# A change to a kernel

A Trainium2 kernel in raw Bass. Each change is traced through the code before it is run; then its result is given, and at the end why.

## The kernel

This version passes the check below.

~~~python
from contextlib import ExitStack
import concourse.bass as bass
from concourse import mybir
ALU = mybir.AluOpType
ACT = mybir.ActivationFunctionType
AX = mybir.AxisListType
F32 = mybir.dt.float32
BF16 = mybir.dt.bfloat16
I32 = mybir.dt.int32
P = 128
LN_EPS = 1e-5
MULT_FLOOR = 1e-7
PREFIX_FLOOR = 1e-7
LN_PREFIX_FLOOR = -16.11809565095832
RGLRU_C = 8.0
RSQRT_BITS = float(0x5F3759DF)
NEWTON_STEPS = 3
NEWTON_OPS = 3 * NEWTON_STEPS + 3
def sandwich_kernel(nc, x, a_param, ig_w, ig_b, ag_w, ag_b, gate_w, expert_bias,
                    w_up, w_down, shared_up, shared_down, out):
    B, T, D = x.shape
    H, BW, _ = ig_w.shape
    E, HID, _ = w_up.shape
    TOK = B * T
    NT = TOK // P
    GT = 4
    GW = GT * P
    NG = TOK // GW
    GPB = NG // B
    HT = E * HID // P
    SH = HID // 2
    NUP = HT + 2
    assert D == P and E * HID % P == 0 and NG == B * GPB and T == GPB * GW
    DOWN = []
    for j in range(HT):
        for e in range(E):
            lo, hi = max(0, e * HID - j * P), min(P, (e + 1) * HID - j * P)
            if lo < hi:
                DOWN.append((j, e, lo, hi))
    NBLK = len(DOWN)
    n_masked = sum((lo > 0) + (hi < P) for _, _, lo, hi in DOWN)
    UP_ORDER = [0, 1, 2, 3, HT, 4, 5, 6, HT + 1, *range(7, HT)]
    CHUNKS = [(0, 4), (4, 8), (8, 11), (11, NUP)]
    POOL_SQ = (1, 3, 4, 6, 7, 8, 9)
    POOL_SQ_0 = (1, 3, 4, 6, 8)
    SHARED = [k for k in range(NUP) if UP_ORDER[k] >= HT]
    def pool_squares(g):
        return POOL_SQ if g else POOL_SQ_0
    def n_pool(g):
        return sum(len(pool_squares(e)) for e in range(g + 1))
    NROUTER = 17
    NLN = 5
    ROUTE = [(0, 5), (5, 8), (8, 11), (11, NROUTER)]
    def ups_of(g, i):
        return [(g + 1, k) for k in range(*CHUNKS[i]) if g + 1 < NG]
    x_dram = x.rearrange("b (c p) d -> p (b c) d", p=P)
    out_dram = out.rearrange("b (c p) d -> p (b c) d", p=P)
    with ExitStack() as ctx:
        def sb(name, shape, dt=F32):
            return ctx.enter_context(nc.sbuf_tensor(name, shape, dt))
        def ps(name, shape, dt=F32):
            return ctx.enter_context(nc.psum_tensor(name, shape, dt))
        def sem(name):
            return ctx.enter_context(nc.semaphore(name))
        psT = ps("psT", [P, GT, P])
        psF = ps("psF", [P, 512])
        psU = ps("psU", [P, 2, 512])
        psZ = ps("psZ", [P, 2, E, P])
        logits = psF[:, P:2 * P].rearrange("p (t e) -> p t e", t=GT)[:, :, 0:E]
        ident = sb("ident", [P, P])
        identb = sb("identb", [P, P], BF16)
        wgx = sb("wgx", [P, P])
        wga = sb("wga", [P, P])
        gate_nat = sb("gate_nat", [E, P])
        gateT = sb("gateT", [P, E])
        ebias = sb("ebias", [P, E])
        rank = sb("rank", [P, E])
        gw_nat = sb("gw_nat", [P, 2, BW])
        head = sb("head", [P, H])
        cols = sb("cols", [P, 16])
        wup_nat = sb("wup_nat", [P, HT, P])
        wdn_nat = sb("wdn_nat", [P, E * HID])
        sup_nat = sb("sup_nat", [SH, 2, P])
        sdn_nat = sb("sdn_nat", [P, HID])
        wupT = sb("wupT", [P, HT, P], BF16)
        rows = sb("rows", [P, NBLK])
        wdT = sb("wdT", [P, NBLK, P], BF16)
        supT = sb("supT", [P, 2, SH])
        sdnT = sb("sdnT", [SH, 2, P])
        x_tok = sb("x_tok", [P, NT, P])
        xn_tok = sb("xn_tok", [P, 2, GT, P])
        xn3_tok = sb("xn3_tok", [P, 2, GT, P])
        xT = sb("xT", [P, NG, GW])
        gx = sb("gx", [P, NG, GW])
        la = sb("la", [P, B, T])
        mu = sb("mu", [P, NG, GW])
        Ls = sb("Ls", [P, T])
        qs = sb("qs", [P, B, T])
        hT = sb("hT", [P, 2, GW])
        x3T = sb("x3T", [P, 2, GW])
        x3b = sb("x3b", [P, 2, GW], BF16)
        gb = sb("gb", [P, 2, HT, GW], BF16)
        hs = sb("hs", [SH, 2, 2, GW])
        zs = sb("zs", [P, 2, E, P], BF16)
        fs = sb("fs", [P, 2, GT, P])
        ob = sb("ob", [P, 2, GT, P])
        st = sb("st", [P, NT, 6])
        mv = sb("mv", [P, 4, NT, 2])
        lnv = sb("lnv", [P, 4, NT])
        rstd = sb("rstd", [P, 4, NT])
        nmr = sb("nmr", [P, 4, NT])
        vn = sb("vn", [P, 3, NT])
        yn = sb("yn", [P, 3, NT])
        rn = sb("rn", [P, 3, NT])
        kk = sb("kk", [P, NT])
        er = sb("er", [P, 2, GT, E])
        rt = sb("rt", [P, 12, GT, E])
        rm = sb("rm", [P, 4, GT])
        w2 = sb("w2", [P, NT, E])
        laf = la[:, :, :].rearrange("p b (g n) -> p (b g) n", n=GW)
        zeroc, epsc, onec, igb, agb, apar, sp4, sp8 = (cols[:, i:i + 1] for i in range(8))
        spt = cols[:, 8:13]
        s_x = [sem(f"s_xload{g}") for g in range(NG)]
        s_wg0 = sem("s_wg0")
        s_gates = sem("s_gates")
        s_wrt = sem("s_wrt")
        s_wup = sem("s_wup")
        s_wdn = sem("s_wdn")
        s_wsh = sem("s_wsh")
        s_id0 = sem("s_id0")
        s_id = sem("s_id")
        s_idb = sem("s_idb")
        s_const = sem("s_const")
        s_rank = sem("s_rank")
        s_sp = sem("s_sp")
        s_spd = sem("s_spd")
        s_wt = sem("s_wt")
        s_we = sem("s_we")
        s_rows = sem("s_rows")
        s_nw = [sem(f"s_nw{k}") for k in range(3)]
        s_lnm = sem("s_lnm")
        s_dv = sem("s_dv")
        s_rv = sem("s_rv")
        s_ln = sem("s_ln")
        s_st = [sem(f"s_st{k}") for k in range(4)]
        s_r = [sem(f"s_r{k}") for k in range(4)]
        s_nm = [sem(f"s_nm{k}") for k in range(4)]
        s_xn0 = sem("s_xn0")
        s_xn = sem("s_xn")
        s_xn3 = sem("s_xn3")
        s_xp = sem("s_xp")
        s_xT = sem("s_xT")
        s_z = sem("s_z")
        s_t = sem("s_t")
        s_ta = sem("s_ta")
        s_a2 = sem("s_a2")
        s_la = sem("s_la")
        s_u = sem("s_u")
        s_ym = sem("s_ym")
        s_m = sem("s_m")
        s_n = sem("s_n")
        s_L = sem("s_L")
        s_lq = sem("s_lq")
        s_q = sem("s_q")
        s_h = sem("s_h")
        s_hp = sem("s_hp")
        s_x2 = sem("s_x2")
        s_x3p = sem("s_x3p")
        s_x3 = sem("s_x3")
        s_x3b = sem("s_x3b")
        s_rt = sem("s_rlog")
        s_er = sem("s_er")
        s_w = sem("s_w")
        s_up = sem("s_up")
        s_relu = sem("s_relu")
        s_sqd = sem("s_sqd")
        s_sqp = sem("s_sqp")
        s_down = sem("s_down")
        s_zs = sem("s_zs")
        s_f = sem("s_f")
        s_fe = sem("s_fe")
        s_y = sem("s_y")
        s_yp = sem("s_yp")
        s_kk = sem("s_kk")
        s_wgb = sem("s_wgb")
        s_o2 = sem("s_o2")
        s_out = [sem(f"s_out{k}") for k in range(2)]
        block = ctx.enter_context(nc.Block())
        def hidden(g, j):
            return gb[:, g % 2, j, :] if j < HT else hs[:, g % 2, j - HT, :]
        def tiles(g):
            return slice(g * GT, (g + 1) * GT)
        PREP = [("small", 0, 5), ("up", 0, 4), ("up", 4, 8), ("up", 8, HT), ("down", 0, 4), ("down", 4, 8),
                ("down", 8, HT)]
        UPS_A, UPS_B, UPS_C = range(0, 4), range(4, 6), range(6, NUP)
        psW = psF[:, :].rearrange("p (t d) -> p t d", d=P)
        @block.sync
        def _(sp):
            for g in range(NG):
                sp.dma_start(x_tok[:, tiles(g), :], x_dram[:, tiles(g), :]).then_inc(s_x[g], 16)
            sp.dma_start(wup_nat[:, :, :], w_up.rearrange("e h d -> (e h) d").rearrange("(j p) d -> p j d", p=P)
                         ).then_inc(s_wup, 16)
            sp.dma_start(wdn_nat[:, :].rearrange("d (e h) -> d e h", e=E), w_down.rearrange("e d h -> d e h")
                         ).then_inc(s_wdn, 16)
            sp.dma_start(sup_nat[:, :, :], shared_up.rearrange("(c p) d -> p c d", p=SH)).then_inc(s_wsh, 16)
            sp.dma_start(sdn_nat[:, :], shared_down).then_inc(s_wsh, 16)
            sp.dma_start(gate_nat[:, :], gate_w).then_inc(s_wrt, 16)
            sp.dma_start(ebias[:, :], expert_bias.rearrange("(o e) -> o e", o=1).broadcast_to([P, E])
                         ).then_inc(s_wrt, 16)
            for g in range(NG):
                sp.wait_ge(s_o2, g + 1)
                sp.dma_start(out_dram[:, tiles(g), :], ob[:, g % 2, :, :]).then_inc(s_out[g % 2], 16)
            for k in range(2):
                sp.wait_ge(s_out[k], 16 * NG // 2)
        @block.gpsimd
        def _(pool):
            nc.gpsimd.memset(head[:, :], 1.0).then_inc(s_wg0, 1)
            nc.gpsimd.memset(ident[:, :], 0.0).then_inc(s_id0, 1)
            pool.wait_ge(s_id0, 1)
            nc.gpsimd.affine_select(out=ident[:, :], in_=ident[:, :], compare_op=ALU.not_equal, fill=1.0, base=0,
                                    pattern=[[-1, P]], channel_multiplier=1).then_inc(s_id, 1)
            pool.wait_ge(s_wg0, 1)
            nc.gpsimd.affine_select(out=head[:, :], in_=head[:, :], compare_op=ALU.is_ge, fill=0.0, base=0,
                                    pattern=[[-BW, H]], channel_multiplier=1).then_inc(s_wg0, 1)
            pool.wait_ge(s_wg0, 2)
            nc.gpsimd.affine_select(out=head[:, :], in_=head[:, :], compare_op=ALU.is_ge, fill=0.0, base=BW - 1,
                                    pattern=[[BW, H]], channel_multiplier=-1).then_inc(s_wg0, 1)
            for e in range(E):
                nc.gpsimd.memset(rank[:, e:e + 1], float(E - e)).then_inc(s_rank, 1)
            nc.gpsimd.memset(rows[:, :], 1.0).then_inc(s_rows, 1)
            for n, (j, e, lo, hi) in enumerate(DOWN):
                if lo > 0:
                    pool.wait_ge(s_rows, 1)
                    nc.gpsimd.affine_select(out=rows[:, n:n + 1], in_=rows[:, n:n + 1], compare_op=ALU.is_ge,
                                            fill=0.0, base=-lo, pattern=[[0, 1]], channel_multiplier=1
                                            ).then_inc(s_rows, 1)
                if hi < P:
                    pool.wait_ge(s_rows, 1)
                    nc.gpsimd.affine_select(out=rows[:, n:n + 1], in_=rows[:, n:n + 1], compare_op=ALU.is_ge,
                                            fill=0.0, base=hi - 1, pattern=[[0, 1]], channel_multiplier=-1
                                            ).then_inc(s_rows, 1)
            def normalise(k, g, dst, done):
                pool.wait_ge(s_nm[k], g + 1)
                for i in range(GT):
                    t = g * GT + i
                    last = nc.gpsimd.tensor_scalar(dst[:, g % 2, i, :], x_tok[:, t, :], rstd[:, k, t:t + 1],
                                                   nmr[:, k, t:t + 1], ALU.mult, ALU.add)
                last.then_inc(done, 1)
            def gate_input(g):
                pool.wait_ge(s_u, g + 1)
                pool.wait_ge(s_m, g + 1)
                nc.gpsimd.tensor_tensor(gx[:, g, :], gx[:, g, :], mu[:, g, :], ALU.mult).then_inc(s_n, 1)
            def log_ratio(b):
                pool.wait_ge(s_L, b + 1)
                nc.gpsimd.tensor_tensor(qs[:, b, 1:T], Ls[:, 1:T], Ls[:, 0:T - 1], ALU.subtract).then_inc(s_lq, 1)
            for g in range(1, NG):
                if g == NLN:
                    for gg in range(GPB):
                        gate_input(gg)
                if g >= 2:
                    pool.wait_ge(s_xp, g - 1)
                normalise(0, g, xn_tok, s_xn)
            def squares(g, lo, hi):
                for k in pool_squares(g):
                    if lo <= k < hi:
                        pool.wait_ge(s_relu, NUP * g + k + 1)
                        v = hidden(g, UP_ORDER[k])
                        nc.gpsimd.tensor_tensor(v, v, v, ALU.mult).then_inc(s_sqp, 1)
            log_ratio(1)
            gate_input(GPB)
            squares(0, 0, NUP)
            log_ratio(2)
            for g in range(NG + 1):
                for i in range(GT):
                    c, d = g + 2, g - 1
                    if i == 2 and c < NG:
                        if c >= 2:
                            pool.wait_ge(s_x3p, c - 1)
                        normalise(2, c, xn3_tok, s_xn3)
                    if (g, i) == (2, 0):
                        log_ratio(3)
                    if i == 1 and g + 3 < NG:
                        gate_input(g + 3)
                    for e, k in ups_of(g, i):
                        if k in pool_squares(e):
                            pool.wait_ge(s_relu, NUP * e + k + 1)
                            v = hidden(e, UP_ORDER[k])
                            nc.gpsimd.tensor_tensor(v, v, v, ALU.mult).then_inc(s_sqp, 1)
                    if i == 3 and d >= 0:
                        pool.wait_ge(s_kk, d + 1)
                        pool.wait_ge(s_fe, GT * (d + 1))
                        for ii in range(2, GT):
                            u = d * GT + ii
                            v = fs[:, d % 2, ii, :]
                            last = nc.gpsimd.tensor_scalar(v, v, rstd[:, 3, u:u + 1], kk[:, u:u + 1],
                                                           ALU.mult, ALU.add)
                        last.then_inc(s_yp, 1)
                        pool.wait_ge(s_yp, d + 1)
                        pool.wait_ge(s_y, d + 1)
                        if d >= 2:
                            pool.wait_ge(s_out[d % 2], 16 * (d // 2))
                        nc.gpsimd.tensor_tensor(ob[:, d % 2, :, :], fs[:, d % 2, :, :], x_tok[:, tiles(d), :],
                                                ALU.add).then_inc(s_o2, 1)
        @block.scalar
        def _(act):
            nc.scalar.preload_act_table_set("natural_log_exp_and_others")
            act.dma_start(gw_nat[:, 0, :], ig_w.rearrange("h i j -> (h i) j")).then_inc(s_gates, 16)
            act.dma_start(gw_nat[:, 1, :], ag_w.rearrange("h i j -> (h i) j")).then_inc(s_gates, 16)
            act.dma_start(apar, a_param.rearrange("(d o) -> d o", o=1)).then_inc(s_gates, 16)
            act.dma_start(igb, ig_b.rearrange("h (j o) -> (h j) o", o=1)).then_inc(s_gates, 16)
            act.dma_start(agb, ag_b.rearrange("h (j o) -> (h j) o", o=1)).then_inc(s_gates, 16)
            lncount = [0]
            def inv_std(k, g):
                act.wait_ge(s_st[k], g + 1)
                nc.scalar.activation(lnv[:, k, tiles(g)], mv[:, k, tiles(g), 1], ACT.Ln, bias=epsc).then_inc(s_ln, 1)
                lncount[0] += 1
                act.wait_ge(s_ln, lncount[0])
                nc.scalar.activation(rstd[:, k, tiles(g)], lnv[:, k, tiles(g)], ACT.Exp,
                                     scale=-0.5).then_inc(s_r[k], 1)
            def evacuate(n):
                kind, lo, hi = PREP[n]
                act.wait_ge(s_wt, n + 1)
                src = psW
                if kind == "up":
                    nc.scalar.copy(wupT[:, lo:hi, :], src[:, 0:hi - lo, :]).then_inc(s_we, 1)
                elif kind == "down":
                    act.wait_ge(s_rows, 1 + n_masked)
                    for m, (j, e, _, _) in enumerate(DOWN):
                        if lo <= j < hi:
                            last = nc.scalar.activation(wdT[:, m, :], src[:, j - lo, :], ACT.Identity,
                                                        bias=zeroc, scale=rows[:, m:m + 1])
                    last.then_inc(s_we, 1)
                else:
                    nc.scalar.copy(supT[:, :, :], src[:, 0:2, 0:SH])
                    nc.scalar.copy(sdnT[:, :, :], src[0:SH, 2:4, :])
                    nc.scalar.copy(gateT[:, :], src[:, 0, SH:SH + E]).then_inc(s_we, 1)
            def copy_xT(g):
                act.wait_ge(s_xp, g + 1)
                nc.scalar.copy(xT[:, g, :], psU[:, g % 2, :]).then_inc(s_xT, 1)
            act.wait_ge(s_const, 1)
            inv_std(0, 0)
            inv_std(0, 1)
            act.wait_ge(s_gates, 16 * 5)
            nc.scalar.activation(spt[:, 0:1], apar, ACT.Abs).then_inc(s_sp, 1)
            act.wait_ge(s_sp, 1)
            nc.scalar.activation(spt[:, 1:2], spt[:, 0:1], ACT.Exp, scale=-1.0).then_inc(s_sp, 1)
            act.wait_ge(s_sp, 2)
            nc.scalar.activation(spt[:, 3:4], spt[:, 1:2], ACT.Ln, bias=onec).then_inc(s_sp, 1)
            inv_std(0, 2)
            copy_xT(0)
            inv_std(0, 3)
            copy_xT(1)
            inv_std(0, 4)
            act.wait_ge(s_spd, 5)
            nc.scalar.preload_act_table_set("exp_and_others")
            def gates(g):
                if 2 <= g + 1 < NG:
                    copy_xT(g + 1)
                act.wait_ge(s_z, g + 1)
                zx = psZ[:, g % 2, 0:4, :].rearrange("p e d -> p (e d)")
                za = psZ[:, g % 2, 4:8, :].rearrange("p e d -> p (e d)")
                nc.scalar.activation(laf[:, g, :], za, ACT.Tanh, bias=agb, scale=0.5).then_inc(s_ta, 1)
                nc.scalar.activation(gx[:, g, :], zx, ACT.Tanh, bias=igb, scale=0.5).then_inc(s_t, 1)
                act.wait_ge(s_ta, g + 1)
                nc.scalar.activation(mu[:, g, :], laf[:, g, :], ACT.Exp, bias=sp8, scale=sp8).then_inc(s_a2, 1)
            def multiplier(g):
                act.wait_ge(s_ym, g + 1)
                nc.scalar.activation(mu[:, g, :], mu[:, g, :], ACT.Ln, scale=-0.25).then_inc(s_lnm, 1)
                act.wait_ge(s_lnm, g + 1 - GPB)
                nc.scalar.activation(mu[:, g, :], mu[:, g, :], ACT.Exp, scale=0.5).then_inc(s_m, 1)
            def ratio(b):
                act.wait_ge(s_lq, b + 1)
                nc.scalar.activation(qs[:, b, 1:T], qs[:, b, 1:T], ACT.Exp).then_inc(s_q, 1)
            def relu(g, k):
                n = NUP * g + k
                act.wait_ge(s_up, n + 1)
                if g >= 2 and k == 0:
                    act.wait_ge(s_down, GT * (g - 1))
                if g >= 2 and k == SHARED[0]:
                    act.wait_ge(s_f, GT * (g - 1))
                rows = P if UP_ORDER[k] < HT else SH
                nc.scalar.activation(hidden(g, UP_ORDER[k]), psU[0:rows, n % 2, :], ACT.Relu).then_inc(s_relu, 1)
            def copy_x3(c):
                act.wait_ge(s_x3p, c + 1)
                if c >= 2:
                    act.wait_ge(s_up, NUP * (c - 1))
                flat = psT[:, :, :].rearrange("p t d -> p (t d)")
                nc.scalar.copy(x3T[:, c % 2, :], flat).then_inc(s_x3, 1)
                nc.scalar.copy(x3b[:, c % 2, :], flat).then_inc(s_x3b, 1)
            for g in range(GPB):
                gates(g)
                evacuate(g)
            nc.scalar.preload_act_table_set("sqrt_and_others")
            for g in range(GPB):
                act.wait_ge(s_ym, g + 1)
                nc.scalar.activation(mu[:, g, :], mu[:, g, :], ACT.Sqrt, scale=-0.25).then_inc(s_m, 1)
            nc.scalar.preload_act_table_set("exp_and_others")
            ratio(0)
            def exp_logits(c):
                act.wait_ge(s_rt, c + 1)
                if c >= 2:
                    act.wait_ge(s_w, c - 1)
                nc.scalar.activation(er[:, c % 2, :, :], logits, ACT.Exp, scale=-1.0).then_inc(s_er, 1)
            for q in range(GPB, NG):
                gates(q)
                if q == NG - 3:
                    copy_x3(0)
                if q < len(PREP) - 2:
                    evacuate(q)
                if q == NG - 2:
                    exp_logits(0)
            copy_x3(1)
            for k in UPS_A[:2]:
                relu(0, k)
            nc.scalar.preload_act_table_set("natural_log_exp_and_others")
            multiplier(GPB)
            ratio(1)
            for k in UPS_A[2:]:
                relu(0, k)
            for k in UPS_B:
                relu(0, k)
            for k in UPS_C:
                relu(0, k)
            exp_logits(1)
            for g in range(NG + 1):
                for i in range(GT):
                    t = GT * g + i
                    c, d = g + 2, g - 1
                    if i == 2 and c < NG:
                        inv_std(2, c)
                    if i == 2 and d >= 0:
                        inv_std(3, d)
                    ups = ups_of(g, i)
                    for e, k in ups[:2]:
                        relu(e, k)
                    if i == 0 and c < NG:
                        inv_std(1, c)
                    for e, k in ups[2:]:
                        relu(e, k)
                    if i == 3 and c < NG:
                        copy_x3(c)
                        act.wait_ge(s_rt, c + 1)
                    if 1 <= t <= NT:
                        u = t - 1
                        act.wait_ge(s_f, u + 1)
                        if u >= 2 * GT and u % GT == 0:
                            act.wait_ge(s_o2, u // GT - 1)
                        nc.scalar.copy(fs[:, (u // GT) % 2, u % GT, :], psF[:, 0:P]).then_inc(s_fe, 1)
                    if i == 3 and c < NG:
                        exp_logits(c)
                    if i == 0 and g + 3 < NG:
                        multiplier(g + 3)
                    if i == 1 and c % 2 == 1 and (c + 1) // 2 < B:
                        ratio((c + 1) // 2)
                    if i == 3 and d >= 0:
                        act.wait_ge(s_kk, d + 1)
                        for ii in range(2):
                            u = d * GT + ii
                            v = fs[:, d % 2, ii, :]
                            last = nc.scalar.activation(v, v, ACT.Identity, bias=kk[:, u:u + 1],
                                                        scale=rstd[:, 3, u:u + 1])
                        last.then_inc(s_y, 1)
        @block.tensor
        def _(pe):
            def prepare(n):
                kind, lo, hi = PREP[n]
                if n >= 1:
                    pe.wait_ge(s_we, n)
                dst = psW
                if kind == "up":
                    pe.wait_ge(s_wup, 16)
                    for j in range(lo, hi):
                        last = nc.tensor.transpose(dst[:, j - lo, :], wup_nat[:, j, :], ident[:, :])
                elif kind == "down":
                    pe.wait_ge(s_wdn, 16)
                    for j in range(lo, hi):
                        last = nc.tensor.transpose(dst[:, j - lo, :], wdn_nat[:, j * P:(j + 1) * P], ident[:, :])
                else:
                    pe.wait_ge(s_wsh, 32)
                    pe.wait_ge(s_wrt, 32)
                    for c in range(2):
                        nc.tensor.transpose(dst[:, c, 0:SH], sup_nat[:, c, :], ident[0:SH, 0:SH])
                        nc.tensor.transpose(dst[0:SH, 2 + c, :], sdn_nat[:, c * SH:(c + 1) * SH], ident[:, :])
                    last = nc.tensor.transpose(dst[:, 0, SH:SH + E], gate_nat[:, :], ident[0:E, 0:E])
                last.then_inc(s_wt, 1)
            def gates(g):
                pe.wait_ge(s_xT, g + 1)
                if g >= 2:
                    pe.wait_ge(s_t, g - 1)
                nc.tensor.matmul(psZ[:, g % 2, 0:4, :].rearrange("p e d -> p (e d)"), wgx[:, :], xT[:, g, :],
                                 start=True, stop=True)
                nc.tensor.matmul(psZ[:, g % 2, 4:8, :].rearrange("p e d -> p (e d)"), wga[:, :], xT[:, g, :],
                                 start=True, stop=True).then_inc(s_z, 1)
            def transpose_x(g):
                pe.wait_ge(s_xn if g else s_xn0, max(g, 1))
                if g >= 2:
                    pe.wait_ge(s_xT, g - 1)
                for i in range(GT):
                    last = nc.tensor.transpose(psU[:, g % 2, i * P:(i + 1) * P], xn_tok[:, g % 2, i, :], ident[:, :])
                last.then_inc(s_xp, 1)
            pe.wait_ge(s_id, 1)
            transpose_x(0)
            transpose_x(1)
            pe.wait_ge(s_wgb, 2)
            for g in range(GPB):
                gates(g)
                transpose_x(g + 2)
                prepare(g)
            def up(g, k):
                n = NUP * g + k
                if n == 0:
                    pe.wait_ge(s_we, PREP.index(("up", 8, HT)) + 1)
                if k == 0:
                    pe.wait_ge(s_x3b, g + 1)
                if n >= 2:
                    pe.wait_ge(s_relu, n - 1)
                else:
                    pe.wait_ge(s_xT, NG)
                j = UP_ORDER[k]
                if j < HT:
                    nc.tensor.matmul(psU[:, n % 2, :], wupT[:, j, :], x3b[:, g % 2, :],
                                     start=True, stop=True).then_inc(s_up, 1)
                else:
                    nc.tensor.matmul(psU[0:SH, n % 2, :], supT[:, j - HT, :], x3T[:, g % 2, :],
                                     start=True, stop=True).then_inc(s_up, 1)
            def down(t):
                g, i = divmod(t, GT)
                if i == 0:
                    pe.wait_ge(s_sqd, NUP * (g + 1) - n_pool(g))
                    pe.wait_ge(s_sqp, n_pool(g))
                if t >= 2:
                    pe.wait_ge(s_zs, t - 1)
                else:
                    pe.wait_ge(s_t, NG)
                if t == 0:
                    pe.wait_ge(s_we, len(PREP))
                m = 0
                started = set()
                while m < NBLK:
                    j, e, _, _ = DOWN[m]
                    both = m + 1 < NBLK and DOWN[m + 1][0] == j and DOWN[m + 1][1] // 4 == e // 4
                    c = 2 if both else 1
                    last = nc.tensor.matmul(psZ[:, t % 2, e:e + c, :].rearrange("p e d -> p (e d)"),
                                            gb[:, g % 2, j, i * P:(i + 1) * P],
                                            wdT[:, m:m + c, :].rearrange("p e d -> p (e d)"),
                                            start=e // 4 not in started, stop=m + c == NBLK, skip_group_check=True)
                    started.add(e // 4)
                    m += c
                last.then_inc(s_down, 1)
            def total(t):
                g, i = divmod(t, GT)
                if i == 0:
                    pe.wait_ge(s_sqp, n_pool(g))
                if i == GT - 1:
                    pe.wait_ge(s_er, min(g + 3, NG))
                pe.wait_ge(s_zs, t + 1)
                if t >= 1:
                    pe.wait_ge(s_fe, t)
                for e in range(E):
                    nc.tensor.matmul(psF[:, 0:P], identb[:, :], zs[:, t % 2, e, :], start=e == 0, stop=False)
                for c in range(2):
                    last = nc.tensor.matmul(psF[:, 0:P], hs[:, g % 2, c, i * P:(i + 1) * P], sdnT[:, c, :],
                                            start=False, stop=c == 1)
                last.then_inc(s_f, 1)
            def transpose_x3(c):
                pe.wait_ge(s_xn3, c + 1)
                pe.wait_ge(s_x2, max(c + 1, 2))
                if c == 1:
                    pe.wait_ge(s_x3b, 1)
                for ii in range(GT):
                    last = nc.tensor.transpose(psT[:, ii, :], xn3_tok[:, c % 2, ii, :], ident[:, :])
                last.then_inc(s_x3p, 1)
            def transpose_h(c):
                pe.wait_ge(s_h, c + 1)
                if c == 1:
                    pe.wait_ge(s_x2, 1)
                if c >= 2:
                    pe.wait_ge(s_x3b, c)
                for ii in range(GT):
                    last = nc.tensor.transpose(psT[:, ii, :], hT[:, c % 2, ii * P:(ii + 1) * P], ident[:, :])
                last.then_inc(s_hp, 1)
            def router_logits(c):
                pe.wait_ge(s_x3, c + 1)
                if c >= 1:
                    pe.wait_ge(s_er, c)
                if c >= 3:
                    pe.wait_ge(s_fe, GT * (c - 2) + 2)
                for ii in range(GT):
                    last = nc.tensor.matmul(logits[:, ii, :], x3T[:, c % 2, ii * P:(ii + 1) * P],
                                            gateT[:, :], start=True, stop=True)
                last.then_inc(s_rt, 1)
            transpose_h(0)
            for q in range(GPB, NG):
                gates(q)
                if q + 2 < NG:
                    transpose_x(q + 2)
                if q == NG - 3:
                    transpose_x3(0)
                if q < len(PREP) - 2:
                    prepare(q)
                if q == GPB + 1:
                    transpose_h(1)
                if q == NG - 2:
                    pe.wait_ge(s_we, len(PREP) - 2)
                    router_logits(0)
            transpose_x3(1)
            for k in UPS_A:
                up(0, k)
            pe.wait_ge(s_er, 1)
            prepare(len(PREP) - 2)
            for k in UPS_B:
                up(0, k)
            prepare(len(PREP) - 1)
            transpose_h(2)
            for k in UPS_C:
                up(0, k)
            pe.wait_ge(s_we, len(PREP))
            router_logits(1)
            pe.wait_ge(s_idb, 1)
            for g in range(NG + 1):
                for i in range(GT):
                    t = GT * g + i
                    c = g + 2
                    ups = ups_of(g, i)
                    if 0 <= t < NT:
                        down(t)
                    for e, k in ups[:2]:
                        up(e, k)
                    if i == 3 and c < NG:
                        transpose_x3(c)
                    if 1 <= t <= NT:
                        total(t - 1)
                    for e, k in ups[2:]:
                        up(e, k)
                    if i == 3 and c < NG:
                        router_logits(c)
                    if i == 3 and c + 1 < NG:
                        transpose_h(c + 1)
        @block.vector
        def _(dve):
            stc = [0]
            newton = [0, 0, 0]
            def bn(k, g, src):
                for i in range(GT):
                    last = nc.vector.bn_stats(st[:, g * GT + i, :], src(i))
                last.then_inc(s_dv, 1)
                stc[0] += 1
            def aggregate(k, g):
                dve.wait_ge(s_dv, stc[0])
                for i in range(GT):
                    last = nc.vector.bn_aggr(mv[:, k, g * GT + i, :], st[:, g * GT + i, :])
                last.then_inc(s_st[k], 1)
            def statistics(k, g, src):
                bn(k, g, src)
                aggregate(k, g)
            def neg_mean(k, g):
                dve.wait_ge(s_r[k], g + 1)
                return nc.vector.scalar_tensor_tensor(out=nmr[:, k, tiles(g)], in0=mv[:, k, tiles(g), 0], scalar=-1.0,
                                                      in1=rstd[:, k, tiles(g)], op0=ALU.mult, op1=ALU.mult
                                                      ).then_inc(s_nm[k], 1)
            def normalise(k, g, dst):
                for i in range(GT):
                    t = g * GT + i
                    last = nc.vector.tensor_scalar(dst[:, g % 2, i, :], x_tok[:, t, :], rstd[:, k, t:t + 1],
                                                   nmr[:, k, t:t + 1], ALU.mult, ALU.add)
                return last
            nc.vector.memset(zeroc, 0.0)
            nc.vector.memset(onec, 1.0)
            nc.vector.memset(epsc, LN_EPS).then_inc(s_const, 1)
            nc.vector.memset(qs[:, :, 0:1], 0.0)
            nc.vector.memset(Ls[:, 0:1], -LN_PREFIX_FLOOR)
            dve.wait_ge(s_id, 1)
            nc.vector.tensor_copy(identb[:, :], ident[:, :]).then_inc(s_idb, 1)
            def rsqrt_step(k, lo, hi, n):
                w = slice(lo * GT, hi * GT)
                v, y, r = vn[:, k, w], yn[:, k, w], rn[:, k, w]
                ts, stt = nc.vector.tensor_scalar, nc.vector.scalar_tensor_tensor
                scale = (-0.5) ** NEWTON_STEPS
                m, part = divmod(n - 2, 3)
                if n == 0:
                    dve.wait_ge(s_st[k], hi)
                    ins = ts(v, mv[:, k, w, 1], 1.0, LN_EPS, ALU.mult, ALU.add)
                else:
                    dve.wait_ge(s_nw[k], newton[k])
                if n == 1:
                    ins = ts(y.bitcast(I32), v.bitcast(I32), -0.5, RSQRT_BITS, ALU.mult, ALU.add)
                if 2 <= n < 2 + 3 * NEWTON_STEPS:
                    if part == 0:
                        ins = stt(out=r, in0=y, scalar=0.25 ** m, in1=y, op0=ALU.mult, op1=ALU.mult)
                    if part == 1:
                        ins = nc.vector.tensor_tensor(r, r, v, ALU.mult)
                    if part == 2:
                        ins = stt(out=y, in0=r, scalar=3.0, in1=y, op0=ALU.subtract, op1=ALU.mult)
                if n == 2 + 3 * NEWTON_STEPS:
                    ts(rstd[:, k, w], y, scale, None, ALU.mult).then_inc(s_r[k], hi - lo)
                    stt(out=nmr[:, k, w], in0=mv[:, k, w, 0], scalar=-scale, in1=y, op0=ALU.mult, op1=ALU.mult
                        ).then_inc(s_nm[k], hi - lo)
                else:
                    ins.then_inc(s_nw[k], 1)
                    newton[k] += 1
            def gate_constants():
                dve.wait_ge(s_gates, 16 * 5)
                dve.wait_ge(s_wg0, 3)
                for n, w in enumerate((wgx, wga)):
                    nc.vector.tensor_tensor(w[:, :].rearrange("p (h j) -> p h j", h=H),
                                            gw_nat[:, n, :].unsqueeze(1).broadcast_to([P, H, BW]),
                                            head[:, :].unsqueeze(2).broadcast_to([P, H, BW]), ALU.mult
                                            ).then_inc(s_wgb, 1)
                nc.vector.tensor_scalar(igb, igb, 0.5, None, ALU.mult).then_inc(s_spd, 1)
                nc.vector.tensor_scalar(agb, agb, 0.5, None, ALU.mult).then_inc(s_spd, 1)
                dve.wait_ge(s_sp, 3)
                nc.vector.scalar_tensor_tensor(out=spt[:, 4:5], in0=apar, scalar=0.0, in1=spt[:, 3:4],
                                               op0=ALU.max, op1=ALU.add).then_inc(s_spd, 1)
                dve.wait_ge(s_spd, 3)
                nc.vector.tensor_scalar(sp4, spt[:, 4:5], -RGLRU_C / 2, None, ALU.mult).then_inc(s_spd, 1)
                nc.vector.tensor_scalar(sp8, spt[:, 4:5], -RGLRU_C, None, ALU.mult).then_inc(s_spd, 1)
            for g in range(NG):
                dve.wait_ge(s_x[g], 16)
                statistics(0, g, lambda i: x_tok[:, g * GT + i, :])
                if 1 <= g <= NLN:
                    neg_mean(0, g - 1)
                if g == 1:
                    dve.wait_ge(s_nm[0], 1)
                    normalise(0, 0, xn_tok).then_inc(s_xn0, 1)
                if g == 2:
                    gate_constants()
            def prefix(b):
                dve.wait_ge(s_la, GPB * (b + 1))
                if b >= 1:
                    dve.wait_ge(s_lq, b)
                nc.vector.tensor_tensor_scan(Ls[:, 1:T], la[:, b, 0:T - 1], zeroc.broadcast_to([P, T - 1]),
                                             -LN_PREFIX_FLOOR, ALU.add, ALU.max).then_inc(s_L, 1)
            dve.wait_ge(s_spd, 5)
            def log_ratio(b):
                dve.wait_ge(s_L, b + 1)
                nc.vector.tensor_tensor(qs[:, b, 1:T], Ls[:, 1:T], Ls[:, 0:T - 1], ALU.subtract).then_inc(s_lq, 1)
            def gate_product(g, n):
                if n == 0:
                    dve.wait_ge(s_t, g + 1)
                    nc.vector.scalar_tensor_tensor(out=gx[:, g, :], in0=gx[:, g, :], scalar=1.0, in1=xT[:, g, :],
                                                   op0=ALU.add, op1=ALU.mult).then_inc(s_u, 1)
                if n == 1:
                    dve.wait_ge(s_a2, g + 1)
                    nc.vector.tensor_scalar(mu[:, g, :], mu[:, g, :], 1.0, -MULT_FLOOR, ALU.subtract,
                                            ALU.min).then_inc(s_ym, 1)
                if n == 2:
                    nc.vector.tensor_scalar(laf[:, g, :], laf[:, g, :], sp4, sp4, ALU.mult, ALU.add).then_inc(s_la, 1)
            def scan(c):
                b, half = divmod(c, GPB)
                dve.wait_ge(s_q, b + 1)
                dve.wait_ge(s_n, c + 1)
                if half:
                    dve.wait_ge(s_h, c)
                if c >= 2:
                    dve.wait_ge(s_hp, c - 1)
                nc.vector.tensor_tensor_scan(hT[:, c % 2, :], qs[:, b, half * GW:(half + 1) * GW], gx[:, c, :],
                                             hT[:, (c - 1) % 2, GW - 1:GW] if half else 0.0,
                                             ALU.mult, ALU.add).then_inc(s_h, 1)
            def square(e, k):
                dve.wait_ge(s_relu, NUP * e + k + 1)
                v = hidden(e, UP_ORDER[k])
                nc.vector.tensor_tensor(v, v, v, ALU.mult).then_inc(s_sqd, 1)
            def router(g, n):
                def R(n):
                    return rt[:, n, :, :]
                def over_e(v):
                    return v.unsqueeze(2).broadcast_to([P, GT, E])
                def over_t(v):
                    return v.unsqueeze(1).broadcast_to([P, GT, E])
                tt = nc.vector.tensor_tensor
                if n == 0:
                    dve.wait_ge(s_er, g + 1)
                    ins = nc.vector.tensor_scalar(R(0), er[:, g % 2, :, :], 1.0, None, ALU.add)
                else:
                    dve.wait_ge(s_rv, (NROUTER - 1) * g + n)
                if n == 1:
                    ins = nc.vector.reciprocal(R(1), R(0))
                if n == 2:
                    ins = tt(R(2), R(1), over_t(ebias[:, :]), ALU.add)
                pick, m = divmod(n - 3, 6)
                src, key, hot = 2 + 4 * pick, 3 + 4 * pick, 5 + 4 * pick
                if 3 <= n <= 13:
                    if m == 0:
                        ins = nc.vector.tensor_reduce(rm[:, 2 * pick, :], R(src), AX.X, ALU.max)
                    if m == 1:
                        ins = tt(R(key), R(src), over_e(rm[:, 2 * pick, :]), ALU.is_equal)
                    if m == 2:
                        ins = tt(R(key + 1), R(key), over_t(rank[:, :]), ALU.mult)
                    if m == 3:
                        ins = nc.vector.tensor_reduce(rm[:, 2 * pick + 1, :], R(key + 1), AX.X, ALU.max)
                    if m == 4:
                        ins = tt(R(hot), R(key + 1), over_e(rm[:, 2 * pick + 1, :]), ALU.is_equal)
                    if m == 5:
                        ins = nc.vector.scalar_tensor_tensor(out=R(6), in0=R(5), scalar=-3e38, in1=R(2),
                                                             op0=ALU.mult, op1=ALU.add)
                if n == 14:
                    ins = tt(R(10), R(5), R(9), ALU.add)
                if n == 15:
                    ins = tt(R(11), R(10), R(1), ALU.mult)
                if n == 16:
                    ins = tt(w2[:, tiles(g), :], R(11), R(11), ALU.mult)
                    ins.then_inc(s_w, 1)
                else:
                    ins.then_inc(s_rv, 1)
            def evacuate_down(n):
                _, lo, hi = PREP[n]
                dve.wait_ge(s_wt, n + 1)
                dve.wait_ge(s_rows, 1 + n_masked)
                for m, (j, e, _, _) in enumerate(DOWN):
                    if lo <= j < hi:
                        last = nc.vector.tensor_scalar(wdT[:, m, :], psW[:, j - lo, :], rows[:, m:m + 1], None,
                                                       ALU.mult)
                last.then_inc(s_we, 1)
            def add_residual(c):
                for ii in range(GT):
                    u = c * GT + ii
                    last = nc.vector.scalar_tensor_tensor(out=x_tok[:, u, :], in0=psT[:, ii, :],
                                                          scalar=rstd[:, 1, u:u + 1], in1=x_tok[:, u, :],
                                                          op0=ALU.mult, op1=ALU.add)
                last.then_inc(s_x2, 1)
            def h_statistics(c):
                dve.wait_ge(s_hp, c + 1)
                statistics(1, c, lambda ii: psT[:, ii, :])
            def x2_statistics(c):
                dve.wait_ge(s_x2, c + 1)
                statistics(2, c, lambda ii: x_tok[:, c * GT + ii, :])
            def gate_products(g):
                for n in range(3):
                    gate_product(g, n)
            gate_products(0)
            gate_products(1)
            prefix(0)
            log_ratio(0)
            for n in range(NEWTON_OPS // 2):
                rsqrt_step(0, NLN, NG, n)
            scan(0)
            for n in range(NEWTON_OPS // 2, NEWTON_OPS):
                rsqrt_step(0, NLN, NG, n)
            scan(1)
            h_statistics(0)
            for n in range(NEWTON_OPS):
                rsqrt_step(1, 0, 1, n)
            dve.wait_ge(s_r[1], 1)
            add_residual(0)
            x2_statistics(0)
            h_statistics(1)
            for n in range(NEWTON_OPS):
                rsqrt_step(2, 0, 1, n)
                rsqrt_step(1, 1, 2, n)
            dve.wait_ge(s_nm[2], 1)
            normalise(2, 0, xn3_tok).then_inc(s_xn3, 1)
            dve.wait_ge(s_r[1], 2)
            add_residual(1)
            gate_product(2, 0)
            x2_statistics(1)
            for n in range(NEWTON_OPS):
                rsqrt_step(2, 1, 2, n)
                if n in (2, 4):
                    gate_product(2, n // 2)
                if n in (6, 8, 10):
                    gate_product(3, n // 2 - 3)
            dve.wait_ge(s_nm[2], 2)
            normalise(2, 1, xn3_tok).then_inc(s_xn3, 1)
            prefix(1)
            gate_products(4)
            gate_products(5)
            gate_products(6)
            gate_products(7)
            scan(2)
            evacuate_down(len(PREP) - 2)
            for k in UPS_A:
                if k not in POOL_SQ_0:
                    square(0, k)
            dve.wait_ge(s_rank, E)
            dve.wait_ge(s_wrt, 32)
            for k in range(UPS_B[0], NUP):
                if k == UPS_B[-1]:
                    evacuate_down(len(PREP) - 1)
                    prefix(2)
                for n in range(2 * (k - UPS_B[0]), NROUTER if k == NUP - 1 else 2 * (k - UPS_B[0]) + 2):
                    router(0, n)
                if k not in POOL_SQ_0:
                    square(0, k)
            for g in range(NG + 1):
                for i in range(GT):
                    t = GT * g + i
                    c, d = g + 2, g - 1
                    steps = iter(range(*ROUTE[i]) if g + 1 < NG else ())
                    def route():
                        for n in steps:
                            router(g + 1, n)
                            break
                    if i == 3 and c + 1 < NG:
                        scan(c + 1)
                    if (g, i) == (1, 3):
                        prefix(3)
                    if i == 0 and c < NG:
                        dve.wait_ge(s_hp, c + 1)
                        bn(1, c, lambda ii: psT[:, ii, :])
                        route()
                        aggregate(1, c)
                    if i == 2 and c < NG:
                        neg_mean(2, c)
                    if i == 1 and c < NG:
                        neg_mean(1, c)
                        add_residual(c)
                        route()
                    if 0 <= t < NT:
                        dve.wait_ge(s_down, t + 1)
                        if i == 0:
                            dve.wait_ge(s_w, g + 1)
                        if t >= 2:
                            dve.wait_ge(s_f, t - 1)
                        nc.vector.tensor_tensor(zs[:, t % 2, :, :], psZ[:, t % 2, :, :],
                                                w2[:, t, :].unsqueeze(2).broadcast_to([P, E, P]),
                                                ALU.mult).then_inc(s_zs, 1)
                    if i == 3:
                        for e, k in ups_of(g, i):
                            if k not in pool_squares(e):
                                square(e, k)
                    if i == 1 and c < NG:
                        dve.wait_ge(s_x2, c + 1)
                        bn(2, c, lambda ii: x_tok[:, c * GT + ii, :])
                        route()
                        aggregate(2, c)
                    route()
                    if 2 <= t <= NT + 1:
                        u = t - 2
                        dve.wait_ge(s_fe, u + 1)
                        ins = nc.vector.bn_stats(st[:, u, :], fs[:, (u // GT) % 2, u % GT, :])
                        if u % GT == GT - 1:
                            ins.then_inc(s_dv, 1)
                            stc[0] += 1
                            route()
                            aggregate(3, d)
                    if i == 2 and d >= 0:
                        neg_mean(3, d)
                        route()
                        dve.wait_ge(s_nm[3], d + 1)
                        nc.vector.tensor_tensor(kk[:, tiles(d)], nmr[:, 1, tiles(d)], nmr[:, 3, tiles(d)],
                                                ALU.add).then_inc(s_kk, 1)
                    route()
                    for e, k in ups_of(g, i):
                        if i < 3 and k not in pool_squares(e):
                            square(e, k)
                            route()
                    for n in steps:
                        router(g + 1, n)
_INS = ['L0_attn_x', 'L0_attn_a_param', 'L0_attn_ig_w', 'L0_attn_ig_b', 'L0_attn_ag_w', 'L0_attn_ag_b',
        'L0_ffn_gate_w', 'L0_ffn_expert_bias', 'L0_ffn_w_up', 'L0_ffn_w_down', 'L0_ffn_shared_w_up',
        'L0_ffn_shared_w_down']
def kernel(**inputs):
    import numpy as _np
    import concourse.bacc as _bacc
    from concourse import mybir as _mybir
    from concourse.bass_utils import run_bass_kernel_spmd as _run
    nc = _bacc.Bacc("TRN2", target_bir_lowering=False, num_devices=1)
    arrays, args = {}, []
    for name in _INS:
        a = _np.ascontiguousarray(inputs[name])
        arrays[f"in_{name}_dram"] = a
        args.append(nc.dram_tensor(f"in_{name}_dram", a.shape, _mybir.dt.from_np(a.dtype), kind="ExternalInput").ap())
    shape = inputs['L0_attn_x'].shape
    args.append(nc.dram_tensor("out_0_dram", shape, _mybir.dt.float32, kind="ExternalOutput").ap())
    sandwich_kernel(nc, *args)
    r = _run(nc, [arrays], core_ids=[0])
    return r.results[0]["out_0_dram"]
~~~

## The check

Each version is built for the chip and then run in the instruction-level simulator with its race detector on. The run must end, and the outputs must be finite and agree with the reference within bounds. A version can fail by a data race, a semaphore race, a deadlock, NaN or inf, wrong values, a read of memory that it has not written, or a refusal by the build. The simulator fills memory that was never written with NaN and refuses most reads of bytes that still belong to an earlier tile.

## Change 1, to the kernel above

~~~diff
--- before.py
+++ after.py
@@ -48,9 +48,12 @@
         return POOL_SQ if g else POOL_SQ_0
     def n_pool(g):
         return sum(len(pool_squares(e)) for e in range(g + 1))
+    SCALED_ACT = (1, 1, 1, 1)
     NROUTER = 17
     NLN = 5
     ROUTE = [(0, 5), (5, 8), (8, 11), (11, NROUTER)]
+    def n_scaled(t):
+        return sum(SCALED_ACT[u % GT] > 0 for u in range(t + 1))
     def ups_of(g, i):
         return [(g + 1, k) for k in range(*CHUNKS[i]) if g + 1 < NG]
     x_dram = x.rearrange("b (c p) d -> p (b c) d", p=P)
@@ -177,6 +180,7 @@
         s_sqp = sem("s_sqp")
         s_down = sem("s_down")
         s_zs = sem("s_zs")
+        s_za = sem("s_za")
         s_f = sem("s_f")
         s_fe = sem("s_fe")
         s_y = sem("s_y")
@@ -430,6 +434,16 @@
                         inv_std(2, c)
                     if i == 2 and d >= 0:
                         inv_std(3, d)
+                    if t < NT and SCALED_ACT[i]:
+                        act.wait_ge(s_down, t + 1)
+                        if i == 0:
+                            act.wait_ge(s_w, g + 1)
+                        if t >= 2:
+                            act.wait_ge(s_f, t - 1)
+                        for e in range(E - SCALED_ACT[i], E):
+                            last = nc.scalar.activation(zs[:, t % 2, e, :], psZ[:, t % 2, e, :], ACT.Identity,
+                                                        bias=zeroc, scale=w2[:, t, e:e + 1])
+                        last.then_inc(s_za, 1)
                     ups = ups_of(g, i)
                     for e, k in ups[:2]:
                         relu(e, k)
@@ -530,6 +544,8 @@
                     pe.wait_ge(s_sqp, n_pool(g))
                 if t >= 2:
                     pe.wait_ge(s_zs, t - 1)
+                    if n_scaled(t - 2):
+                        pe.wait_ge(s_za, n_scaled(t - 2))
                 else:
                     pe.wait_ge(s_t, NG)
                 if t == 0:
@@ -554,6 +570,8 @@
                 if i == GT - 1:
                     pe.wait_ge(s_er, min(g + 3, NG))
                 pe.wait_ge(s_zs, t + 1)
+                if n_scaled(t):
+                    pe.wait_ge(s_za, n_scaled(t))
                 if t >= 1:
                     pe.wait_ge(s_fe, t)
                 for e in range(E):
@@ -911,8 +929,9 @@
                             dve.wait_ge(s_w, g + 1)
                         if t >= 2:
                             dve.wait_ge(s_f, t - 1)
-                        nc.vector.tensor_tensor(zs[:, t % 2, :, :], psZ[:, t % 2, :, :],
-                                                w2[:, t, :].unsqueeze(2).broadcast_to([P, E, P]),
+                        ev = E - SCALED_ACT[i]
+                        nc.vector.tensor_tensor(zs[:, t % 2, 0:ev, :], psZ[:, t % 2, 0:ev, :],
+                                                w2[:, t, 0:ev].unsqueeze(2).broadcast_to([P, ev, P]),
                                                 ALU.mult).then_inc(s_zs, 1)
                     if i == 3:
                         for e, k in ups_of(g, i):
~~~

### Trace

1. The diff, hunk by hunk.
- Hunk 1: adds `SCALED_ACT = (1, 1, 1, 1)` and `n_scaled(t)`.
- Hunk 2: adds semaphore `s_za`.
- Hunk 3: ScalarE gains, per tile t < NT, waits on `s_down`, `s_w`, `s_f` and an Identity activation from `psZ[:, t % 2, E-1, :]` to `zs[:, t % 2, E-1, :]`, scale `w2[:, t, e:e + 1]`, bias `zeroc`, incrementing `s_za`.
- Hunk 4: `down(t)` also waits on `s_za >= n_scaled(t - 2)` for t >= 2.
- Hunk 5: `total(t)` also waits on `s_za >= n_scaled(t)`.
- Hunk 6: the VectorE multiply shrinks to experts `0:ev` of `psZ`, `w2`, `zs`; it still increments `s_zs`.

2. Sizes. The input shapes are not printed, but the code fixes most. `psZ[:, g % 2, 4:8, :]` needs E of at least 8, and the eight banks of PSUM allow no more: with E = 8 `psZ` is [128, 2, 8, 128] fp32, 8192 bytes per partition, four banks. With `psT` (1), `psF` (1), `psU` (2) all eight banks are taken. `gate_products(7)`, `prefix(3)` and `ratio((c + 1) // 2)` give NG = 8, B = 4, GPB = 2, NT = 32. So `ev = 7` for every i, and ScalarE handles e = 7 only.

3. Counts of `s_za`. Every entry of `SCALED_ACT` is positive, so `n_scaled(t) = t + 1`. ScalarE increments once per t in 0..31, in order, on the activation itself. `total(0)` needs 1, `total(31)` needs 32; `down(2)` needs 1, `down(31)` needs 30. At g = 8, t = 32..35, `t < NT` skips the block. The totals match, and a single in-order producer leaves each value with one meaning.

4. Legality. ScalarE may read PSUM in fp32 and write bf16 to SBUF. The scale is a [128, 1] fp32 SBUF pointer, the same form as `scale=rows[:, m:m + 1]` in `evacuate`, and the Trainium skill's page "ScalarE: Activation LUTs" lists per-partition pointer scale and bias, with identity in every table set. The VectorE op has one PSUM input, shape [128, 7, 128], against a broadcast [128, 7, 128]. No space changes apart from one semaphore.

5. Data order of the new read and write. Is `psZ[:, t % 2, 7, :]` complete? `act.wait_ge(s_down, t + 1)` precedes it, and `s_down` rides on the last matmul of `down(t)`. Is `w2` written? `router(g, 16)` writes `w2[:, tiles(g), :]` and increments `s_w`; ScalarE waits for `g + 1` at i = 0, and that wait stands before i = 1..3 in its stream. `zeroc` is set by the first VectorE memset, two instructions ahead of the `s_const` increment that ScalarE awaits; its earlier activations already use it as bias. Overwrite of `zs[:, t % 2, 7, :]`: its reader is `total(t - 2)`, whose last matmul raises `s_f` to t - 1, the value awaited. For t = 2 that is `s_f >= 1`, `total(0)`. Overwrite of the `psZ` slot by `down(t + 2)` is held by hunk 4. `total(t)` reads all eight experts after `s_zs >= t + 1` and `s_za >= t + 1`. Bytes of `zs`: VectorE writes 0..1791 of the slot, ScalarE 1792..2047; disjoint and complete.

6. Can the new waits close a cycle? At trip t TensorE runs `down(t)`, two ups, `total(t - 1)`, the rest.
- ScalarE at trip t needs `down(t)`, the first TensorE item of trip t. `down(t)` needs `s_zs >= t - 1`, `s_za >= t - 1` (trip t - 2), and at i = 0 the squares of group g, whose relus lie in trips of g - 1. All are earlier in the ScalarE stream.
- `s_f >= t - 1` is `total(t - 2)`, in TensorE's trip t - 1, needing `s_za >= t - 1` and `s_fe >= t - 2`, the copy in ScalarE's trip t - 2. When t - 2 has i = 3 it needs `s_er >= min(g + 3, NG)`, from `exp_logits(g + 2)` in that same trip t - 2, or for g = 6 from `exp_logits(7)` in an earlier trip. Earlier again.
- `s_w >= g + 1` at (g, 0): `router(g, 16)` ends VectorE's trip (g - 1, 3), which needs relus, `s_fe`, `s_q` and `s_er` values from ScalarE trips before (g, 0). For g = 0, `router(0, 16)` runs before the last `square(0, k)` and needs relus of `UPS_C`, which precede the loop.
- At i = 2, `inv_std(2, c)` and `inv_std(3, d)` precede the new block; they need VectorE's `aggregate(2, c)` of trip i = 1 and `aggregate(3, d)`, issued at u = t' - 2 with u % 4 = 3, so also i = 1. Those need `down(t - 1)` and `s_fe`, nothing from the new block at t.
- The relus of trip t now sit behind `down(t)`, which already precedes their ups on TensorE.
No wait points forward in the ScalarE stream, so the run can end.

7. Banks. Slot s of `psZ` starts at byte 4096·s; expert e takes bytes 512·e to 512·e + 511. Experts 0..3 fill one bank and experts 4..7 the next, as `start=e // 4 not in started` confirms. For t = 0: VectorE reads `psZ[:, 0, 0:7, :]`, bytes 0..3583, both banks of slot 0. ScalarE reads `psZ[:, 0, 7, :]`, bytes 3584..4095, the second bank. Both cover all 128 partitions, so all four quadrants of that bank are shared.

8. Does anything order these two reads? VectorE waits on `s_down >= t + 1`, `s_w >= g + 1`, `s_f >= t - 1`. ScalarE waits on the same three values. VectorE never waits on `s_za`; ScalarE never waits on `s_zs`. Indirect paths at t = 0: ScalarE's last wait before the block is `exp_logits(1)` on `s_rt >= 2`, then `s_w >= 1`, raised by VectorE before its loop. VectorE at (0, 0) runs `bn(1, 2)`, `route()` (needs `s_er >= 2`, raised before the ScalarE block), `aggregate(1, 2)`, then the multiply. ScalarE's `inv_std(1, 2)`, which waits on that aggregate, comes after the new block and the aggregate precedes the multiply anyway. So neither read is ordered after the other. The same holds at a middle trip, t = 13, and at t = 31: `total(t)` waits for both and is downstream of both.

9. Do disjoint reads conflict? The Trainium skill's page "PSUM — Partial Sum Buffer" states that two different engines on one bank and quadrant at once raise a collision error, ScalarE read against VectorE read included, also at disjoint columns of the bank, and that colliding readers mostly get wrong data. Both reads are released by the same `s_down` increment, so the overlap is the expected case. Before the change only VectorE read this slot in the main loop.

10. Arithmetic. `Identity(psZ * w2 + 0)` rounded to bf16 equals the former product for expert 7, so values are unaffected apart from the conflict.

11. Weighing. Build, counts, written bytes and liveness close in steps 3 to 6. The one fault is the unordered ScalarE and VectorE access to the second bank of a `psZ` slot, present from t = 0 on every trip and independent of schedule as a missing order. Whether the detector flags read against read per bank is not printed; the check names PSUM bank conflicts among races and the hardware rule covers this pair. The forecast is a data race.

Verdict before the run: it fails with a data race (chance of passing: 17 in 100).

### Result

The version failed with a data race.

~~~text
PsumBankConflict: PSUM bank conflict (core 0): DVE READ(psZ) and the earlier Activation READ(psZ) both use PSUM bank 5, partitions 0-31, and nothing orders them: the earlier instruction is Activation instruction #88 and engine DVE is only synchronized with Activation instructions through #87.
Prior Instruction I-574 : ACT Activation wait:S[s_w]>=1 out=[dt.bfloat16@zs_set+896:[[2048, 128], [1, 128]]] in=[dt.float32@psZ_set+896:[[2048, 128], [1, 128]], dt.float32@cols_set:[[16, 128], [1, 1]], dt.float32@w2_set+7:[[256, 128], [1, 1]], 0] func=ActivationFunctionType.Identity  update:S[s_za]++1
Current Instruction I-2942 : DVE TensorTensor wait:S[s_w]>=1 out=[dt.bfloat16@zs_set:[[2048, 128], [1, 896]]] in=[dt.float32@psZ_set:[[2048, 128], [1, 896]], dt.float32@w2_set:[[256, 128], [1, 7], [0, 128]]] op=AluOpType.mult  update:S[s_zs]++1
~~~

## Trying a fix

Steps 7 to 9 found this fault. PSUM bank 5 is the upper bank of `psZ` slot 0: I-574 reads expert 7, I-2942 experts 0 to 6. ScalarE must wait for the same tile's `s_zs`; the opposite order would delay VectorE's multiply.

~~~diff
--- before.py
+++ after.py
@@ -441,4 +441,5 @@
                         if t >= 2:
                             act.wait_ge(s_f, t - 1)
+                        act.wait_ge(s_zs, t + 1)
                         for e in range(E - SCALED_ACT[i], E):
                             last = nc.scalar.activation(zs[:, t % 2, e, :], psZ[:, t % 2, e, :], ACT.Identity,
~~~

The increment of `s_zs` rides on VectorE's multiply, so waiting for `t + 1` puts ScalarE's read after it on every tile; `down(t + 2)` still waits for both readers. The new risk is a cycle. VectorE's work before that multiply needs ScalarE items of earlier trips, or `inv_std(2, c)`, which stands before the block at i = 2. No count or space changes, so a pass is likely. Chance of passing: 91 in 100.

The patched version passed the check.

The run confirms the added `s_zs` wait in the simulator; the patched version was not run on a chip. It cures the fault: ScalarE's read of expert 7 now follows VectorE's multiply of the same tile. The split `(1, 1, 1, 1)` stays, but those two instructions can no longer overlap, not even with the multiply's reads of experts 0..3 in the other bank. ScalarE's own waits on `s_down`, `s_w` and `s_f` become redundant.

## Why change 1 failed

The deciding rule is in the Trainium skill's page "PSUM — Partial Sum Buffer": two engines on one bank and quadrant at once collide, read against read and disjoint columns included. The base kernel had no such pair of reads, because only VectorE read the slot after `down(t)`. By that page a run on a chip would go wrong when the reads overlap: a collision error and, mostly, wrong read data (not run on a chip).

The trace in hindsight. The forecast was right. Steps 7 to 9 decided it.

Step 6 is inexact in two places that do not change its result: at i = 3 with `c < NG`, `transpose_x3(c)` runs before `total(t - 1)`, and for g = 0 the relus that `down(0)` needs run before the loop. Step 11 has a false remark: it says that the check "names PSUM bank conflicts among races", but the printed check lists "a data race" and does not mention PSUM banks.

Step 2 inferred E = 8 and NG = 8 from code; the strides 2048 and 256 agree with them. The result settles step 11's doubt: the detector flags read against read per bank, first at t = 0.

To carry over. When two of TensorE, ScalarE and VectorE access PSUM, convert each slice to bytes and check that the two slices share no 2 KiB bank on the same 32-partition quadrant, or that one access waits for the other; disjoint columns of one bank and quadrant still collide.
